# A change to a kernel

A Trainium2 kernel in raw Bass. Each change is traced through the code before it is run; then its result is given, and at the end why.

## The inputs

The reference program's inputs, by name, type and shape:

~~~text
x: float32 [4, 512, 512]
ctx_512: float32 [4, 512, 128]
mask_SxS2_bk1: bool [512, 512]
mask_BxS2_bf0: bool [4, 512]
g_xattn: float32 [1]
g_ffn: float32 [1]
L0_xattn_Wq: float32 [128, 128]
L0_xattn_bq: float32 [128]
L0_xattn_Wk: float32 [128, 128]
L0_xattn_bk: float32 [128]
L0_ffn_Wg: float32 [8, 512]
L0_ffn_W1: float32 [8, 256, 512]
L0_ffn_W2: float32 [8, 512, 256]
L0_ffn_W3: float32 [8, 256, 512]
L0_ffn_bias: float32 [8]
~~~

## The kernel

This version passes the check below. Parts that the changes do not touch are left out, as marked.

~~~python
from contextlib import ExitStack
import concourse.bass as bass
from concourse import mybir
F32 = mybir.dt.float32
F32R = mybir.dt.float32r
BF16 = mybir.dt.bfloat16
U8 = mybir.dt.uint8
I32 = mybir.dt.int32
U32 = mybir.dt.uint32
ALU = mybir.AluOpType
ACT = mybir.ActivationFunctionType
AX_X = mybir.AxisListType.X
ds = bass.ds
P = 128
EPS = 1e-5
MASKED = -1e30
LOWEST = -1e29
SCRATCH = 2048
SPARE = 2 * P
def flamingo_routed_block(nc, x, ctx_t, wqk_t, bqk, gains_bias, attn_mask, key_mask, wg_t, w13, w2, out):
    B, S, D = x.shape
    E = w13.shape[1]
    KC = D // P
    NT = S // P
    TOK = B * S
    TILES = TOK // P
    FC = w2.shape[2] // D
    F = FC * P
    W13 = KC * 2 * F
    W2 = FC * D
    REGION = TOK
    LIST = 2 * TILES + E - 1
    XR = 6
    XG = 3
    GROUPS = (7, 4, 5)
    START = (0, 7, 11)
    END = (7, 11, 16)
    MOST = max(GROUPS)
    SEGMENTS = (7, 8, LIST - 15)
    FIRST = (0, 7, 15, LIST)
    READY = (7, 11, TILES)
    UNITS = 3 * E
    PIECE = W13 // 2
    SPLITS = (1, 1, 2, 2, 1, 2, 1, 2, 1, 1, 1, 2, 1, 1, 2, 1)
    LO_BY_POOL = (0, 1, 2, 4, 6, 7, 9, 10)
    LOADS = {0: (2,), 1: (3,), 2: (4,), 4: (5,), 5: (6,), 6: (7,), 7: (8,), 8: (9, 10, 11), 9: (12,), 10: (13,), 11: (14,),
             12: (15,)}
    SCATTERS = {9: (0, 0, 3), 10: (0, 3, 6), 11: (0, 6, 10), 12: (0, 10, 14)}
    LATE_SCATTERS = {0: (1, 6, 8), 4: (2, 0, 2), 5: (2, 2, 3), 6: (2, 3, 5), 7: (2, 5, 6), 8: (2, 6, 8), 9: (2, 8, 9),
                     10: (2, 9, 10)}
    SPINS = 5
    SLOT_SEMS = 16
    ROWS = (E - 1) * REGION + LIST * P
    RPP = ROWS // P
    assert (B, S, D, E, FC) == (4, 512, 512, 8, 2) and ROWS % P == 0
    with ExitStack() as ctx:
        def sb(name, shape, dt=F32):
            return ctx.enter_context(nc.sbuf_tensor(name, shape, dt))
        def psum(name):
            return ctx.enter_context(nc.psum_tensor(name, [P, 512], F32))
        def sem(name):
            return ctx.enter_context(nc.semaphore(name))
        ctx.enter_context(nc.allow_low_precision(reason="sums of small whole numbers"))
        xn_rows = nc.dram_tensor("xn_rows", [TOK + SPARE, D], F32)
        table = nc.dram_tensor("slot_table", [ROWS, 2], I32)
        w13_hi = sb("w13_hi", [P, E * W13], F32R)
        w13_lo = sb("w13_lo", [P, E * W13], F32R)
        w2_hi = sb("w2_hi", [P, E * W2], F32R)
        w2_lo = sb("w2_lo", [P, E * W2], F32R)
        rows = sb("rows", [P, 2 * XG, D])
        xg = rows[:, 0:XG]
        y = rows[:, XG:XG + 2]
        gate = rows[:, XG + 2].rearrange("p (r s) -> p r s", r=2)
        xt_hi = sb("xt_hi", [P, 2, KC, P], F32R)
        xt_lo = sb("xt_lo", [P, 2, KC, P], F32R)
        gt_hi = sb("gt_hi", [P, F], F32R)
        gt_lo = sb("gt_lo", [P, F], F32R)
        slot = sb("slot", [P, LIST, 2], I32)
        first_phase = w2_hi[:].bitcast(F32)
        def early(first, n):
            return first_phase[:, first * D:(first + n) * D]
        zero_rows = early(0, 1)
        attn_u8 = early(1, 1).bitcast(U8).rearrange("p (t s) -> p t s", t=NT)
        slot_number = early(2, 1)[:, 0:RPP].bitcast(I32)
        key_u8 = early(2, 1)[0:B, 2 * P:2 * P + S // 4].bitcast(U8)
        table_start = early(3, 1)[:, 0:2 * RPP].bitcast(I32).rearrange("p (i c) -> p i c", c=2)
        ctx_sb = early(6, 1)
        q_sb = early(7, 1)
# ... lines 89 to 98 left out
        earlier = sb("earlier", [P, P], BF16)
        ones = sb("ones", [P, P], BF16)
        before = sb("before", [P, E, E], BF16)
        minus_half = sb("minus_half", [P, NT])
        choice = sb("choice", [P, 2, E], I32)
        region_start = sb("region_start", [P, E], I32)
        tile_edge = sb("tile_edge", [P, TILES + 1], I32)
        position = sb("position", [P, LIST], I32)
        ones_row = sb("ones_row", [P, E])
        bn1 = sb("bn1", [P, NT, 6])
# ... lines 109 to 115 left out
        rgain = sb("rgain", [P, NT])
        sum2 = sb("sum2", [P, NT])
        nmean2 = sb("nmean2", [P, NT])
        sqsum2 = sb("sqsum2", [P, NT])
        tg = sb("tg", [P, 2])
        half_gain = sb("half_gain", [P, 1])
        sig = sb("sig", [P, MOST, E])
        sc = sb("sc", [P, MOST, E])
        compared = sb("compared", [P, 2, MOST, E, E], BF16)
        rank = sb("rank", [P, MOST, E])
        chosen = sb("chosen", [P, TILES, E], BF16)
        chosen_sum = sb("chosen_sum", [P, E], BF16)
        wsum = sb("wsum", [P, MOST])
        wrec = sb("wrec", [P, MOST])
        wts = sb("wts", [P, MOST, E])
        slots_all = sc
        is_choice = sb("is_choice", [P, MOST, 2, E])
        parts = sb("parts", [P, MOST, 2, E])
        slot_index = sb("slot_index", [P, 2, MOST, 2], U32)
        entry = sb("entry", [P, TILES, 2, 2], I32)
        used = sb("used", [P, len(SEGMENTS), E])
        compared_f32 = compared[:].rearrange("p c t e f -> p (c t e f)").bitcast(F32)
        full_tiles = compared_f32[:, 0:E * TILES].rearrange("p (e t) -> p e t", e=E)
        passed = compared_f32[:, 0:SEGMENTS[-1] * (E - 1)].rearrange("p (i e) -> p i e", e=E - 1)
        small = [compared_f32[:, 200 + 8 * n:208 + 8 * n] for n in range(5)]
        n_tiles, unused, tiles_up_to, taken = small[0:4]
        row_step = small[4][:, 0:E - 1]
        first_row = compared_f32[:, 240:240 + SEGMENTS[-1]]
        row_sum = compared_f32[:, 280:280 + SEGMENTS[-1]]
        list_expert = sb("list_expert", [P, LIST], I32)
        list_row = sb("list_row", [P, LIST], I32)
        list_landed = sb("list_landed", [P, LIST], I32)
        landed_base = sb("landed_base", [P, LIST + 1], I32)
        bank = [psum(f"bank{i}") for i in range(8)]
        ps_s = bank[0:2]
        ps_neg, ps_t, ps_early, ps_q, ps_k, ps_l = bank[2:]
        ps_pos = (ps_early[:, 0:(MOST + 1) * E], ps_neg[:, 0:(MOST + 1) * E], ps_l[:, 2 * P:2 * P + (MOST + 1) * E])
# ... lines 153 to 168 left out
        s_entry_out = [sem(f"s_entry_out{g}") for g in range(len(GROUPS))]
        s_slot_in = [sem(f"s_slot_in{r}") for r in range(SLOT_SEMS)]
        s_xg_in = [sem(f"s_xg_in{r}") for r in range(XG)]
        s_add = [sem(f"s_add{r}") for r in range(2)]
        s_set = sem("s_set")
        s_const = sem("s_const")
        s_numbers = sem("s_numbers")
        s_ident_bf = sem("s_ident_bf")
        s_table_start = sem("s_table_start")
# ... lines 178 to 207 left out
        s_wt = sem("s_wt")
        s_slots = sem("s_slots")
        s_ls = sem("s_ls")
        s_list = sem("s_list")
        s_xlo = sem("s_xlo")
        s_gate = sem("s_gate")
        s_gated = sem("s_gated")
        s_gt = sem("s_gt")
        s_proj = sem("s_proj")
        s_scores = sem("s_scores")
        s_neg = sem("s_neg")
        s_xpose = sem("s_xpose")
        s_logits = sem("s_logits")
        s_pos = sem("s_pos")
        s_x = sem("s_x")
        s_h = sem("s_h")
        s_g = sem("s_g")
        s_o = sem("s_o")
        RT = 6
        WT = 8
        LS = 14
        CONSTS = 13
        EXPERTS_LISTED = (1, 4, 7)
        ROWS_LISTED = (2, 5, 8)
        LANDED_LISTED = (3, 6, 9)
        def segment(i):
            return sum(i >= first for first in FIRST[1:-1])
        def group_ending(tile):
            return END.index(tile + 1) if tile + 1 in END else None
        def units_in(step):
            done = sum(SPLITS[:step])
            return range(done, done + SPLITS[step])
        def raw(unit):
            first, n = (w13_lo, unit) if unit < 2 * E else (w2_lo, unit - 2 * E)
            return first[:, n * PIECE:(n + 1) * PIECE].bitcast(F32)
        def high(unit):
            first, n = (w13_hi, unit) if unit < 2 * E else (w2_hi, unit - 2 * E)
            return first[:, n * PIECE:(n + 1) * PIECE]
        def low(unit):
            first, n = (w13_lo, unit) if unit < 2 * E else (w2_lo, unit - 2 * E)
            return first[:, n * PIECE:(n + 1) * PIECE]
        def lo_by_dve(unit):
            return unit not in LO_BY_POOL
        def x_row(tile):
            return rows[:, (tile + 2) % XR]
        def normed_row(tile):
            if tile == TILES - 1:
                return x_row(TILES - 3)
            return early(15, 1) if tile % 2 == 0 else early(13, 1)
        def normed_columns(tile):
            row = x_row(TILES - 2) if tile == TILES - 1 else early(12, 1)
            return row.rearrange("p (k s) -> p k s", k=KC)
        block = ctx.enter_context(nc.Block())
        @block.sync
        def _(sp):
            def load_ctx(b):
                if b > 0:
                    sp.wait_ge(s_proj, 2 * b)
                sp.dma_start(ctx_sb[:], ctx_t[b]).then_inc(s_ctx_in, 16)
            def load_x(tile):
                b, t = divmod(tile, NT)
                sp.dma_start(x_row(tile), x[b, t * P:(t + 1) * P, :]).then_inc(s_x_in[tile % XR], 16)
            def store_x1(tile):
                sp.wait_ge(s_x1, tile + 1)
                sp.dma_start(out[SPARE + tile * P:SPARE + (tile + 1) * P, :], x_row(tile)).then_inc(s_x1_out[tile % XR], 16)
            def store_xn(tile):
                sp.wait_ge(s_xn, tile + 1)
                sp.dma_start(xn_rows[SPARE + tile * P:SPARE + (tile + 1) * P, :], normed_row(tile)).then_inc(s_xn_out[tile % 2], 16)
            def reuse_x(tile):
                sp.wait_ge(s_x1_out[tile % XR], 16 * (tile // XR + 1))
                load_x(tile + XR)
            def load_slots(i):
                if i >= SLOT_SEMS:
                    sp.wait_ge(s_slot_in[i % SLOT_SEMS], 16 * (i // SLOT_SEMS))
                if i >= FIRST[2] + 4:
                    sp.wait_ge(s_x, i - 8)
                row = sp.value_load(list_row[0:1, i:i + 1], min_val=0, max_val=ROWS - P)
                sp.dma_start(slot[:, i, :], table[ds(row, P), :]).then_inc(s_slot_in[i % SLOT_SEMS], 16)
            def listed(k):
                sp.wait_ge(s_list, ROWS_LISTED[k])
                for g, n in enumerate(GROUPS):
                    if END[g] <= READY[k]:
                        sp.wait_ge(s_entry_out[g], 16 * 2 * n)
            sp.dma_start(wqk_sb[:], wqk_t).then_inc(s_wqk_in, 16)
            load_ctx(0)
            load_x(0)
            sp.dma_start(bqk_sb[:], bqk).then_inc(s_bqk_in, 16)
            sp.dma_start(key_u8, key_mask).then_inc(s_key_in, 16)
            load_x(1)
            sp.dma_start(gb_sb[:], gains_bias.partition_broadcast(P)).then_inc(s_gains_in, 16)
            for tile in range(2, XR):
                load_x(tile)
            sp.dma_start(wg_sb[:], wg_t).then_inc(s_wg_in, 16)
            load_ctx(1)
            sp.wait_ge(s_set, 1)
            for first in range(0, SPARE, P):
                sp.dma_start(xn_rows[first:first + P, :], zero_rows).then_inc(s_start_out, 16)
                sp.dma_start(out[first:first + P, :], zero_rows).then_inc(s_start_out, 16)
            sp.wait_ge(s_table_start, 2)
            sp.dma_start(table[:].rearrange("(p i) c -> p (i c)", p=P),
                         table_start.rearrange("p i c -> p (i c)")).then_inc(s_start_out, 16)
            for step in range(TILES + 2):
                if 2 <= step:
                    store_xn(step - 2)
                if 2 <= step and step - 2 + XR < TILES:
                    reuse_x(step - 2)
                if step == TILES - 1:
                    listed(0)
                    for i in range(4):
                        load_slots(i)
                if 1 <= step <= TILES:
                    store_x1(step - 1)
                if step % NT == 3 and step // NT + 2 < B:
                    load_ctx(step // NT + 2)
                if step == TILES - 1:
                    for i in range(4, FIRST[1]):
                        load_slots(i)
            for k in (1, 2):
# ... lines 326 to 329 left out
        def _(pool):
            def row_scales(step):
# ... lines 332 to 334 left out
                if last:
                    pool.wait_ge(s_sq, step)
                    pool.tensor_scalar(variances[:, ring, 1:2], sqsum2[:, (step - 1) % NT:(step - 1) % NT + 1], 1.0 / D, EPS,
                                       ALU.mult, ALU.add).then_inc(s_ve2, 1)
                if first:
                    pool.wait_ge(s_mv1, step + 3)
                    pool.tensor_scalar(variances[:, ring, 0:1], mv1[:, ring, 1:2], EPS, float(P), ALU.add,
                                       ALU.mult).then_inc(s_ve1, 1)
                    pool.wait_ge(s_ve1, step + 3)
                if last:
# ... lines 345 to 347 left out
            def row_done(tile):
                pool.wait_ge(s_xn, tile + 1)
                pool.wait_ge(s_x1_out[tile % XR], 16 * (tile // XR + 1))
            def normed(tile):
                col = slice(tile % NT, tile % NT + 1)
                if tile == TILES - 1:
                    row_done(TILES - 3)
                elif tile >= 2:
                    pool.wait_ge(s_xpose, tile - 1)
                    pool.wait_ge(s_xn_out[tile % 2], 16 * (tile // 2))
                pool.wait_ge(s_rstd, tile + 4)
                pool.tensor_scalar(normed_row(tile), x_row(tile), nmean2[:, col], rstds[:, (tile + 3) % NT, 1:2],
                                   ALU.add, ALU.mult).then_inc(s_xn, 1)
            def split_lo(unit):
                pool.wait_ge(s_hi, unit + 1)
                pool.tensor_tensor(low(unit), raw(unit), high(unit).bitcast(F32), ALU.subtract).then_inc(s_lo_pool, 1)
            def enter_slots(g, first, last):
                pool.wait_ge(s_slots, 2 * g + 2)
                if g == 0:
                    pool.wait_ge(s_start_out, 80)
                for t, c in ((n // 2, n % 2) for n in range(first, last)):
                    pool.indirect_dma_start(
                        out=table[:, :], out_offset=bass.IndirectOffsetOnAxis(ap=slot_index[:, g % 2, t, c:c + 1], axis=0),
                        in_=entry[:, START[g] + t, c, :], in_offset=None).then_inc(s_entry_out[g], 16)
            def gather(i):
                if i in FIRST:
                    for r in range(2):
                        pool.wait_ge(s_xn_out[r], 16 * len(range(r, READY[segment(i)], 2)))
                pool.wait_ge(s_slot_in[i % SLOT_SEMS], 16 * (i // SLOT_SEMS + 1))
                if i >= XG:
                    pool.wait_ge(s_x, i - XG + 1)
                else:
                    row_done(TILES - XR + i)
                pool.indirect_dma_start(
                    out=xg[:, i % XG, :], out_offset=None, in_=xn_rows[0:SPARE + P * READY[segment(i)], :],
                    in_offset=bass.IndirectOffsetOnAxis(ap=slot[:, i, 0:1].bitcast(U32), axis=0),
                ).then_inc(s_xg_in[i % XG], 16)
            def add_rows(i):
# ... lines 386 to 388 left out
                if i >= 3:
                    pool.wait_ge(s_list, LANDED_LISTED[segment(i)])
                    landed = pool.value_load(list_landed[0:1, i:i + 1], min_val=16, max_val=16 * LIST)
                pool.wait_ge(s_y, i + 1)
                if i >= 2:
                    pool.wait_ge(s_add[i % 2], 16 * (i // 2))
                if i >= 3:
                    pool.wait_ge(s_add[(i - 1) % 2], landed)
                elif i > 0:
                    pool.wait_ge(s_add[(i - 1) % 2], 16)
                pool.indirect_dma_start(
                    out=out[0:SPARE + P * READY[segment(i)], :],
                    out_offset=bass.IndirectOffsetOnAxis(ap=slot[:, i, 0:1].bitcast(U32), axis=0),
                    in_=y[:, i % 2, :], in_offset=None, compute_op=ALU.add).then_inc(s_add[i % 2], 16)
            pool.memset(zero_rows, 0.0).then_inc(s_set, 1)
            pool.memset(ident[:], 0.0).then_inc(s_set, 1)
            pool.memset(earlier[:], 1.0).then_inc(s_set, 1)
            pool.memset(before[:], 1.0).then_inc(s_set, 1)
            pool.iota(slot_number, pattern=[[1, RPP]], base=0, channel_multiplier=RPP).then_inc(s_numbers, 1)
            pool.memset(table_start[:, :, 1], 0).then_inc(s_table_start, 1)
            pool.wait_ge(s_set, 4)
            pool.affine_select(out=ident[:], in_=ident[:], compare_op=ALU.not_equal, fill=1.0, base=0,
                               pattern=[[-1, P]], channel_multiplier=1).then_inc(s_const, 1)
            pool.memset(minus_half[:], -0.5).then_inc(s_const, 1)
            pool.affine_select(out=earlier[:], in_=earlier[:], compare_op=ALU.is_gt, fill=0.0, base=0,
                               pattern=[[1, P]], channel_multiplier=-1).then_inc(s_const, 1)
            pool.affine_select(out=before[:], in_=before[:], compare_op=ALU.is_gt, fill=0.0, base=0,
                               pattern=[[1, E], [-1, E]], channel_multiplier=0).then_inc(s_const, 1)
            pool.memset(ones[:], 1.0).then_inc(s_const, 1)
            pool.memset(ones_row[:], 1.0).then_inc(s_const, 1)
            pool.memset(used[:, 0, :], 0.0).then_inc(s_const, 1)
            pool.iota(entry[:], pattern=[[P, TILES], [0, 4]], base=SPARE, channel_multiplier=1).then_inc(s_const, 1)
            pool.iota(choice[:], pattern=[[1, 2], [0, E]], base=0, channel_multiplier=0).then_inc(s_const, 1)
            pool.iota(region_start[:], pattern=[[REGION, E]], base=0, channel_multiplier=0).then_inc(s_const, 1)
            pool.iota(tile_edge[:], pattern=[[P, TILES + 1]], base=0, channel_multiplier=0).then_inc(s_const, 1)
            pool.iota(landed_base[:], pattern=[[16, (LIST + 1) // 2], [0, 2]], base=0,
                      channel_multiplier=0).then_inc(s_const, 1)
            pool.iota(position[:], pattern=[[1, LIST]], base=0, channel_multiplier=0).then_inc(s_const, 1)
            pool.wait_ge(s_const, CONSTS)
            row_scales(-2)
            row_scales(-1)
            for step in range(TILES):
                row_scales(step)
                if step >= 1:
                    normed(step - 1)
                    for unit in units_in(step - 1):
                        if unit in LO_BY_POOL:
                            split_lo(unit)
                if step in SCATTERS:
                    enter_slots(*SCATTERS[step])
# ... lines 439 to 456 left out
        def _(act):
            def project(b):
                for i, (bank_, to) in enumerate(((ps_q, q_sb), (ps_k, k_sb))):
                    act.wait_ge(s_proj, 2 * b + i + 1)
                    if b > 0 and i == 0:
                        act.wait_ge(s_scores, b * NT)
                    act.activation(to, bank_[:], ACT.Identity, bias=bqk_sb[:, i:i + 1]).then_inc(s_qk, 1)
            def exponentials(tile):
                t = tile % NT
                act.wait_ge(s_nb, tile + 1)
                act.activation(ps_s[tile % 2][:], prob, ACT.Exp, bias=nbias[:, t:t + 1],
                               scale=rstds[:, t, 0:1], accum_out=prob_sum[:, t:t + 1]).then_inc(s_exp, 1)
            def squares(tile):
                t = tile % NT
                act.wait_ge(s_nmean, tile + 1)
                act.activation(ps_s[tile % 2][:], x_row(tile), ACT.Square, bias=nmean2[:, t:t + 1],
                               accum_out=sqsum2[:, t:t + 1]).then_inc(s_sq, 1)
            def transposed(tile):
                act.wait_ge(s_xpose, tile + 1)
                if tile >= 1:
                    act.wait_ge(s_logits, tile)
                if tile == TILES - 1:
                    row_done(TILES - 2)
                act.copy(normed_columns(tile).rearrange("p k s -> p (k s)"), ps_t[:]).then_inc(s_xt, 1)
# ... lines 481 to 502 left out
            def router_tanh(g):
                n = GROUPS[g]
                act.wait_ge(s_logits, END[g])
                if g > 0:
                    act.wait_ge(s_wt, WT * g)
                act.activation(sig[:, 0:n].rearrange("p t e -> p (t e)"), ps_l[:, 0:n * E], ACT.Tanh,
                               scale=0.5).then_inc(s_lt, 1)
            def gathered_hi(i):
                act.wait_ge(s_x, i + 1)
                if i >= 2:
                    act.wait_ge(s_h, i - 1)
                act.copy(xt_hi[:, i % 2].rearrange("p k s -> p (k s)"), ps_x[i % 2][:]).then_inc(s_xhi, 1)
            def hidden_tanh(i):
                act.wait_ge(s_h, i + 1)
                if i >= 2:
                    act.wait_ge(s_g, i - 1)
                elif i == 0:
                    row_done(TILES - 1)
                act.activation(gate[:, i % 2, :], ps_h[i % 2][:, 0:F], ACT.Tanh, scale=0.5).then_inc(s_th, 1)
            def weighted_rows(i):
                act.wait_ge(s_o, i + 1)
                if i >= 2:
                    act.wait_ge(s_add[i % 2], 16 * (i // 2))
                else:
                    row_done(TILES - 3 + i)
                    if i == 0:
                        act.wait_ge(s_xpose, TILES)
                        act.wait_ge(s_xn_out[1], 16 * (TILES // 2))
                    else:
                        act.wait_ge(s_logits, TILES)
                act.activation(y[:, i % 2, :], ps_o[i % 2][:], ACT.Copy, scale=slot[:, i, 1:2].bitcast(F32)).then_inc(s_y, 1)
            def row_done(tile):
                act.wait_ge(s_xn, tile + 1)
                act.wait_ge(s_x1_out[tile % XR], 16 * (tile // XR + 1))
            def load_weights(n):
                e = n % E
                to, of, width = (w13_lo, w13, W13) if n < E else (w2_lo, w2, W2)
                act.dma_start(to[:, e * width:(e + 1) * width].bitcast(F32), of[:, e, :]).then_inc(s_w_in[e], 16)
# ... lines 541 to 553 left out
            for step in range(TILES):
# ... lines 555 to 560 left out
                if step == END[0] + 1:
                    router_tanh(0)
                elif step == END[1] + 1:
                    router_tanh(1)
                squares(step)
# ... lines 566 to 571 left out
            transposed(TILES - 2)
            split_hi(UNITS - 2)
            gathered_hi(0)
            transposed(TILES - 1)
            gathered_hi(1)
            split_hi(UNITS - 1)
            for i in range(LIST):
                hidden_tanh(i)
# ... lines 580 to 587 left out
        def _(dve):
            def first_stats(tile):
                col = slice(tile % NT, tile % NT + 1)
                dve.wait_ge(s_x_in[tile % XR], 16 * (tile // XR + 1))
                dve.bn_stats(bn1[:, tile % NT, :], x_row(tile)).then_inc(s_bn1, 1)
                dve.wait_ge(s_bn1, tile + 1)
                dve.bn_aggr(mv1[:, tile % NT, :], bn1[:, tile % NT, :]).then_inc(s_mv1, 1)
            def scores(tile):
                t = tile % NT
                dve.wait_ge(s_scores, tile + 1)
                dve.scalar_tensor_tensor(out=prob, in0=x_row(tile), scalar=mv1[:, t, 0:1],
                                         in1=ps_s[tile % 2][:], op0=ALU.subtract, op1=ALU.mult).then_inc(s_z, 1)
                dve.wait_ge(s_z, tile + 1)
                dve.wait_ge(s_neg, tile + 1)
                dve.tensor_tensor_reduce(prob, prob, ps_neg[:], 1.0, LOWEST, ALU.add,
                                         ALU.max, zmax[:, t:t + 1]).then_inc(s_zmax, 1)
            def score_bias(tile):
                t = tile % NT
                dve.wait_ge(s_zmax, tile + 1)
                dve.wait_ge(s_rstd, tile + 1)
                dve.tensor_scalar(nbias[:, t:t + 1], zmax[:, t:t + 1], rstds[:, t, 0:1], -1.0, ALU.mult,
                                  ALU.mult).then_inc(s_nb, 1)
            def residual(tile):
                t = tile % NT
                col = slice(t, t + 1)
                row = x_row(tile)
                dve.wait_ge(s_exp, tile + 1)
                dve.reciprocal(rden[:, col], prob_sum[:, col]).then_inc(s_rden, 1)
                dve.wait_ge(s_rden, tile + 1)
                dve.tensor_scalar(rgain[:, col], rden[:, col], tg[:, 0:1], None, ALU.mult).then_inc(s_rgain, 1)
                dve.wait_ge(s_rgain, tile + 1)
                dve.scalar_tensor_tensor(out=row, in0=ps_s[tile % 2][:], scalar=rgain[:, col], in1=row, op0=ALU.mult,
                                         op1=ALU.add, accum_out=sum2[:, col]).then_inc(s_x1, 1)
                dve.wait_ge(s_x1, tile + 1)
                dve.tensor_scalar(nmean2[:, col], sum2[:, col], -1.0 / D, None, ALU.mult).then_inc(s_nmean, 1)
            def rank_step(g, step, instruction):
                instruction.then_inc(s_rt, 1)
                dve.wait_ge(s_rt, RT * g + step)
            def router_ranks(g):
                n = GROUPS[g]
                full = [P, n, E, E]
                gate_bias = gb_sb[:, 2:2 + E].unsqueeze(1).to_broadcast([P, n, E])
                other = sc[:, 0:n].unsqueeze(2).to_broadcast(full)
                own = sc[:, 0:n].unsqueeze(3).to_broadcast(full)
                above = compared[:, 0, 0:n]
                ties = compared[:, 1, 0:n]
                dve.wait_ge(s_lt, g + 1)
                if g > 0:
                    dve.wait_ge(s_slots, 2 * g)
                rank_step(g, 1, dve.tensor_scalar(sig[:, 0:n], sig[:, 0:n], 0.5, 0.5, ALU.mult, ALU.add))
                rank_step(g, 2, dve.tensor_tensor(sc[:, 0:n], sig[:, 0:n], gate_bias, ALU.add))
                dve.tensor_tensor(above, other, own, ALU.is_gt).then_inc(s_rt, 1)
                rank_step(g, 4, dve.tensor_tensor(ties, other, own, ALU.is_equal))
                rank_step(g, 5, dve.tensor_tensor(ties, ties, before[:].unsqueeze(1).to_broadcast(full), ALU.mult))
                rank_step(g, 6, dve.tensor_tensor(above, above, ties, ALU.add))
                dve.tensor_reduce(rank[:, 0:n], above, AX_X, ALU.add).then_inc(s_chosen, 1)
                dve.wait_ge(s_chosen, 3 * g + 1)
                dve.tensor_scalar(chosen[:, START[g]:END[g], :], rank[:, 0:n], 2.0, None, ALU.is_lt).then_inc(s_chosen, 1)
                if g > 0:
                    dve.wait_ge(s_pos, g)
                    dve.tensor_reduce(chosen_sum[:], chosen[:, 0:START[g], :].rearrange("p t e -> p e t"), AX_X,
                                      ALU.add).then_inc(s_chosen, 1)
                else:
                    dve.memset(chosen_sum[:], 0.0).then_inc(s_chosen, 1)
            def weight_step(g, step, instruction):
                instruction.then_inc(s_wt, 1)
                dve.wait_ge(s_wt, WT * g + step)
            def router_weights(g):
                n = GROUPS[g]
                both = [P, n, 2, E]
                weight_step(g, 1, dve.scalar_tensor_tensor(out=wts[:, 0:n], in0=rank[:, 0:n], scalar=2.0, in1=sig[:, 0:n],
                                                           op0=ALU.is_lt, op1=ALU.mult))
                weight_step(g, 2, dve.tensor_reduce(wsum[:, 0:n], wts[:, 0:n], AX_X, ALU.add))
                weight_step(g, 3, dve.reciprocal(wrec[:, 0:n], wsum[:, 0:n]))
                dve.scalar_tensor_tensor(out=wts[:, 0:n], in0=wts[:, 0:n], scalar=half_gain[:],
                                         in1=wrec[:, 0:n].unsqueeze(2).to_broadcast([P, n, E]), op0=ALU.mult,
                                         op1=ALU.mult).then_inc(s_wt, 1)
                weight_step(g, 5, dve.tensor_tensor(is_choice[:, 0:n], rank[:, 0:n].unsqueeze(2).to_broadcast(both),
                                                    choice[:].unsqueeze(1).to_broadcast(both), ALU.is_equal))
                weight_step(g, 6, dve.tensor_tensor(parts[:, 0:n], is_choice[:, 0:n],
                                                    wts[:, 0:n].unsqueeze(2).to_broadcast(both), ALU.mult))
                dve.tensor_reduce(entry[:, START[g]:END[g], :, 1].bitcast(F32), parts[:, 0:n], AX_X,
                                  ALU.add).then_inc(s_slots, 1)
            one = slice(0, 1)
            def list_step(k, step, instruction):
                instruction.then_inc(s_ls, 1)
                dve.wait_ge(s_ls, LS * k + step)
            def router_slots(g):
                n = GROUPS[g]
                last = g == len(GROUPS) - 1
                counts = ps_pos[g][one, n * E:(n + 1) * E].unsqueeze(2).to_broadcast([1, E, TILES])
                edges = tile_edge[one, 0:TILES] if last else tile_edge[one, 1:TILES + 1]
                dve.wait_ge(s_pos, g + 1)
                weight_step(g, 7, dve.tensor_tensor(slots_all[:, 0:n],
                                                    ps_pos[g][:, 0:n * E].rearrange("p (t e) -> p t e", t=n),
                                                    region_start[:].unsqueeze(1).to_broadcast([P, n, E]), ALU.add))
                if END[g] in READY:
                    list_step(READY.index(END[g]), 1,
                              dve.tensor_tensor(full_tiles[one], counts, edges.unsqueeze(1).to_broadcast([1, E, TILES]),
                                                ALU.is_gt if last else ALU.is_ge))
                dve.wait_ge(s_slots, 2 * g + 1)
                weight_step(g, 8, dve.tensor_tensor(parts[:, 0:n], is_choice[:, 0:n],
                                                    slots_all[:, 0:n].unsqueeze(2).to_broadcast([P, n, 2, E]), ALU.mult))
                if g >= 2:
                    dve.wait_ge(s_entry_out[g - 2], 16 * 2 * GROUPS[g - 2])
                dve.tensor_reduce(slot_index[:, g % 2, 0:n], parts[:, 0:n], AX_X, ALU.add).then_inc(s_slots, 1)
            def list_tiles(k):
                n, first = SEGMENTS[k], FIRST[k]
                tiles = slice(first, first + n)
                each = [1, n, E - 1]
                list_step(k, 2, dve.tensor_reduce(n_tiles[one], full_tiles[one], AX_X, ALU.add))
                list_step(k, 3, dve.tensor_tensor(unused[one], n_tiles[one], used[one, k, :], ALU.subtract))
                list_step(k, 4, dve.tensor_tensor_scan(tiles_up_to[one], ones_row[one], unused[one], 0.0, ALU.mult, ALU.add))
                list_step(k, 5, dve.tensor_tensor(passed[one, 0:n], position[one, 0:n].unsqueeze(2).to_broadcast(each),
                                                  tiles_up_to[one, 0:E - 1].unsqueeze(1).to_broadcast(each), ALU.is_ge))
                dve.tensor_reduce(list_expert[one, tiles], passed[one, 0:n], AX_X, ALU.add).then_inc(s_list, 1)
                list_step(k, 6, dve.tensor_tensor(row_step[one], used[one, k, 1:E], n_tiles[one, 0:E - 1], ALU.subtract))
                list_step(k, 7, dve.tensor_scalar(row_step[one], row_step[one], float(P), float(REGION), ALU.mult, ALU.add))
                dve.wait_ge(s_list, EXPERTS_LISTED[k])
                list_step(k, 8, dve.tensor_tensor(passed[one, 0:n], passed[one, 0:n],
                                                  row_step[one].unsqueeze(1).to_broadcast(each), ALU.mult))
                list_step(k, 9, dve.tensor_scalar(first_row[one, 0:n], position[one, 0:n], used[one, k, 0:1], float(P),
                                                  ALU.add, ALU.mult))
                list_step(k, 10, dve.tensor_reduce(row_sum[one, 0:n], passed[one, 0:n], AX_X, ALU.add))
                dve.tensor_tensor(list_row[one, tiles], row_sum[one, 0:n], first_row[one, 0:n], ALU.add).then_inc(s_list, 1)
                begin = max(first, 1)
                behind, m = slice(begin, first + n), first + n - begin
                dve.wait_ge(s_list, ROWS_LISTED[k])
                list_step(k, 11, dve.tensor_tensor(row_sum[one, 0:m], list_expert[one, behind],
                                                   list_expert[one, begin - 1:first + n - 1], ALU.not_equal))
                dve.scalar_tensor_tensor(out=list_landed[one, behind], in0=row_sum[one, 0:m], scalar=16.0,
                                         in1=landed_base[one, begin - 1:first + n - 1], op0=ALU.mult,
                                         op1=ALU.add).then_inc(s_list, 1)
                if k + 1 < len(SEGMENTS):
                    list_step(k, 12, dve.tensor_scalar(taken[one], tiles_up_to[one], float(n), None, ALU.min))
                    list_step(k, 13, dve.tensor_tensor(used[one, k + 1, :], used[one, k, :], taken[one], ALU.add))
                    list_step(k, 14, dve.tensor_tensor(used[one, k + 1, 1:E], used[one, k + 1, 1:E], taken[one, 0:E - 1],
                                                       ALU.subtract))
            def gathered_lo(i):
                dve.wait_ge(s_xhi, i + 1)
                dve.tensor_tensor(xt_lo[:, i % 2].rearrange("p k s -> p (k s)"), ps_x[i % 2][:],
                                  xt_hi[:, i % 2].rearrange("p k s -> p (k s)").bitcast(F32),
                                  ALU.subtract).then_inc(s_xlo, 1)
            def gate_rows(i):
                dve.wait_ge(s_th, i + 1)
                dve.scalar_tensor_tensor(out=gate[:, i % 2, :], in0=gate[:, i % 2, :], scalar=1.0, in1=ps_h[i % 2][:, 0:F],
                                         op0=ALU.add, op1=ALU.mult).then_inc(s_gate, 1)
                dve.wait_ge(s_gate, i + 1)
                dve.tensor_tensor(gate[:, i % 2, :], gate[:, i % 2, :], ps_h[i % 2][:, F:2 * F], ALU.mult).then_inc(s_gated, 1)
            def gated_transposed(i):
                dve.wait_ge(s_g, i + 1)
                if i > 0:
                    dve.wait_ge(s_o, i)
                dve.tensor_copy(gt_hi[:], ps_g[:, 0:F]).then_inc(s_gt, 1)
                dve.wait_ge(s_gt, 2 * i + 1)
                dve.tensor_tensor(gt_lo[:], ps_g[:, 0:F], gt_hi[:].bitcast(F32), ALU.subtract).then_inc(s_gt, 1)
            def split_lo(unit):
                dve.wait_ge(s_hi, unit + 1)
                dve.tensor_tensor(low(unit), raw(unit), high(unit).bitcast(F32), ALU.subtract).then_inc(s_lo_dve, 1)
            dve.wait_ge(s_numbers, 1)
            dve.tensor_scalar(table_start[:, :, 0], slot_number, SPARE - 1, None,
                              ALU.bitwise_and).then_inc(s_table_start, 1)
            dve.wait_ge(s_key_in, 16)
            dve.tensor_scalar(key_neg, key_u8, MASKED, None, ALU.mult).then_inc(s_key_neg, 1)
            dve.wait_ge(s_const, CONSTS)
            dve.tensor_copy(ident_bf[:], ident[:]).then_inc(s_ident_bf, 1)
# ... lines 754 to 757 left out
            for step in range(TILES):
                scores(step)
                score_bias(step)
                if step == 1:
                    dve.tensor_scalar(half_gain[:], tg[:, 1:2], 0.5, None, ALU.mult).then_inc(s_hg, 1)
                    dve.wait_ge(s_hg, 1)
                if step > 0:
                    for unit in units_in(step - 1):
                        if lo_by_dve(unit):
                            split_lo(unit)
                if step + 3 < TILES:
                    first_stats(step + 3)
                residual(step)
                if step == END[0] + 1:
                    router_ranks(0)
                    router_weights(0)
                elif step == END[0] + 2:
                    router_slots(0)
                    list_tiles(0)
            router_ranks(1)
            router_weights(1)
            gathered_lo(0)
            router_slots(1)
            gathered_lo(1)
            for unit in range(2 * E + 5, UNITS):
                split_lo(unit)
            for i in range(LIST):
                gate_rows(i)
                if i + 2 < LIST:
                    gathered_lo(i + 2)
                gated_transposed(i)
                if i == 0:
                    list_tiles(1)
                elif i == 2:
                    router_ranks(2)
                elif i == 3:
                    router_weights(2)
                    router_slots(2)
                elif i == 4:
                    list_tiles(2)
        @block.tensor
        def _(pe):
            def project(b):
                pe.wait_ge(s_ctx_in, 16 * (b + 1))
                if b > 0:
                    pe.wait_ge(s_qk, 2 * b)
                for i, bank_ in enumerate((ps_q, ps_k)):
                    pe.matmul(bank_[:], wqk_sb[:, i * P:(i + 1) * P], ctx_sb, start=True, stop=True).then_inc(s_proj, 1)
            def scores(tile):
                b, t = divmod(tile, NT)
                pe.wait_ge(s_qk, 2 * b + 2)
                if tile >= 2:
                    pe.wait_ge(s_sq, tile - 1)
                pe.matmul(ps_s[tile % 2][:], q_sb[:, t * P:(t + 1) * P], k_sb, start=True, stop=True).then_inc(s_scores, 1)
            def masks(tile):
                b, t = divmod(tile, NT)
                if tile > 0:
                    pe.wait_ge(s_zmax, tile)
                if b == 0:
                    pe.wait_ge(s_attn_neg, t + 1)
                pe.matmul(ps_neg[:], ident_bf[:], attn_neg[:, t, :], start=True, stop=False)
                pe.matmul(ps_neg[:], ident_bf[0:B, b:b + 1].to_broadcast([B, P]), key_neg, start=False,
                          stop=True).then_inc(s_neg, 1)
            def spin(projected):
                pe.wait_ge(s_qk, 2 * projected)
                for _ in range(SPINS):
                    pe.matmul(ps_q[:], ident_bf[:], attn_neg[:, 0, :], start=True, stop=True)
            def transpose(tile):
                pe.wait_ge(s_xn, tile + 1)
                if tile >= 1:
                    pe.wait_ge(s_xt, tile)
                for k in range(KC):
                    mm = pe.transpose(ps_t[:, k * P:(k + 1) * P], normed_row(tile)[:, k * P:(k + 1) * P], ident[:])
                mm.then_inc(s_xpose, 1)
            def logits(tile):
                g = sum(tile >= end for end in END)
                t = tile - START[g]
                pe.wait_ge(s_xt, tile + 1)
                if t == 0 and g > 0:
                    pe.wait_ge(s_lt, g)
                for k in range(KC):
                    mm = pe.matmul(ps_l[:, t * E:(t + 1) * E], normed_columns(tile)[:, k, :], wg_sb[:, k, :], start=(k == 0),
                                   stop=(k == KC - 1))
                mm.then_inc(s_logits, 1)
            def positions(g):
# ... lines 843 to 845 left out
                pe.wait_ge(s_chosen, 3 * g + 3)
                pe.wait_ge(s_slots, 2 * g)
                if g == 1:
                    pe.wait_ge(s_zmax, TILES)
# ... lines 850 to 861 left out
            def expert(i):
                if i in FIRST:
                    pe.wait_ge(s_list, EXPERTS_LISTED[segment(i)])
                return pe.value_load(list_expert[0:1, i:i + 1], min_val=0, max_val=E - 1)
            def gathered(i):
                pe.wait_ge(s_xg_in[i % XG], 16 * (i // XG + 1))
                if i >= 2:
                    pe.wait_ge(s_xlo, i - 1)
                elif i == 1:
                    pe.wait_ge(s_qk, 2 * B)
                else:
                    pe.wait_ge(s_slots, 2)
                    pe.wait_ge(s_ls, 1)
                for k in range(KC):
                    mm = pe.transpose(ps_x[i % 2][:, k * P:(k + 1) * P], xg[:, i % XG, k * P:(k + 1) * P], ident[:])
                mm.then_inc(s_x, 1)
            def hidden(i, e):
# ... lines 879 to 883 left out
                for k in range(KC):
                    hi = w13_hi[:, ds(e * W13 + k * 2 * F, 2 * F)]
                    lo = w13_lo[:, ds(e * W13 + k * 2 * F, 2 * F)]
                    pe.matmul(ps_h[i % 2][:], xt_hi[:, i % 2, k, :], hi, start=(k == 0), stop=False)
                    pe.matmul(ps_h[i % 2][:], xt_hi[:, i % 2, k, :], lo, start=False, stop=False)
                    mm = pe.matmul(ps_h[i % 2][:], xt_lo[:, i % 2, k, :], hi, start=False, stop=(k == KC - 1))
                mm.then_inc(s_h, 1)
            def gate_transpose(i):
                pe.wait_ge(s_gated, i + 1)
                if i > 0:
                    pe.wait_ge(s_gt, 2 * i)
                else:
                    pe.wait_ge(s_slots, 4)
                for c in range(FC):
                    mm = pe.transpose(ps_g[:, c * P:(c + 1) * P], gate[:, i % 2, c * P:(c + 1) * P], ident[:])
                mm.then_inc(s_g, 1)
            def output(i, e):
                pe.wait_ge(s_gt, 2 * i + 2)
                if i >= 2:
                    pe.wait_ge(s_y, i - 1)
                elif i == 1:
                    pe.wait_ge(s_xt, TILES)
                else:
                    pe.wait_ge(s_lo_dve, sum(lo_by_dve(unit) for unit in range(UNITS)))
                for c in range(FC):
                    cols = slice(c * P, (c + 1) * P)
                    hi = w2_hi[:, ds(e * W2 + c * D, D)]
                    lo = w2_lo[:, ds(e * W2 + c * D, D)]
                    pe.matmul(ps_o[i % 2][:], gt_hi[:, cols], hi, start=(c == 0), stop=False)
                    pe.matmul(ps_o[i % 2][:], gt_hi[:, cols], lo, start=False, stop=False)
# ... lines 914 to 945 left out
            pe.wait_ge(s_lo_dve, sum(lo_by_dve(unit) for unit in range(2 * E)))
            last, e = None, expert(0)
            for i in range(LIST):
                hidden(i, e)
# ... lines 950 to 967 left out
def kernel(x, ctx_512, mask_SxS2_bk1, mask_BxS2_bf0, g_xattn, g_ffn, L0_xattn_Wq, L0_xattn_bq, L0_xattn_Wk,
# ... lines 969 to 973 left out
    B, S, D = x.shape
    E, F, _ = L0_ffn_W1.shape
    fc, kc = F // P, D // P
    def hidden_layout(w):
        return np.asarray(w).reshape(E, F, kc, P).transpose(3, 0, 2, 1)
# ... lines 979 to 994 left out
    ins = [nc.dram_tensor(n, a.shape, mybir.dt.from_np(a.dtype), kind="ExternalInput").ap()
           for n, a in arrays.items()]
    out = nc.dram_tensor("out", (B * S + SPARE, D), F32, kind="ExternalOutput").ap()
# ... lines 998 to 1001 left out
~~~

## The check

Each version is built for the chip and then run in the instruction-level simulator with its race detector on. The run must end, and the outputs must be finite and agree with the reference within bounds. A version can fail by a data race, a semaphore race, a deadlock, NaN or inf, wrong values, a read of memory that it has not written, or a refusal by the build. The simulator fills memory that was never written with NaN and refuses most reads of bytes that still belong to an earlier tile. The race detector takes semaphore waits and drains, with what follows from them, as order. Queue order serves between TensorE's matmuls and transposes, except in the row-tile case below; on another engine it does not order a compute instruction's write after an earlier compute instruction's read, whatever the distance. It also counts as data races, when nothing orders them, two engines on one PSUM bank and 32-partition quadrant, reads included; two matmuls from different row tiles of one tiling mode into one bank and quadrant; and two Pool instructions in which different Q7 cores both read or both write the same 16 partitions, the cores being counted from each operand's start partition. A wait on an engine's compute instruction covers its earlier compute instructions. Most reads of SBUF or PSUM bytes last written under another tensor's name are refused, padding included.

## Change 1, to the kernel above

~~~diff
--- before.py
+++ after.py
@@ -63,6 +63,7 @@
         ctx.enter_context(nc.allow_low_precision(reason="sums of small whole numbers"))
         xn_rows = nc.dram_tensor("xn_rows", [TOK + SPARE, D], F32)
         table = nc.dram_tensor("slot_table", [ROWS, 2], I32)
+        by_place = table[:].rearrange("(p i) c -> p i c", p=P)
         w13_hi = sb("w13_hi", [P, E * W13], F32R)
         w13_lo = sb("w13_lo", [P, E * W13], F32R)
         w2_hi = sb("w2_hi", [P, E * W2], F32R)
@@ -131,6 +132,8 @@
         slots_all = sc
         is_choice = sb("is_choice", [P, MOST, 2, E])
         parts = sb("parts", [P, MOST, 2, E])
+        slot_of, place = rank[:, :, 0:2].bitcast(I32), rank[:, :, 2:4].bitcast(I32)
+        by_tile = rank[:, :, 4:6]
         slot_index = sb("slot_index", [P, 2, MOST, 2], U32)
         entry = sb("entry", [P, TILES, 2, 2], I32)
         used = sb("used", [P, len(SEGMENTS), E])
@@ -224,7 +227,7 @@
         s_g = sem("s_g")
         s_o = sem("s_o")
         RT = 6
-        WT = 8
+        WT = 11
         LS = 14
         CONSTS = 13
         EXPERTS_LISTED = (1, 4, 7)
@@ -281,8 +284,8 @@
                     sp.wait_ge(s_slot_in[i % SLOT_SEMS], 16 * (i // SLOT_SEMS))
                 if i >= FIRST[2] + 4:
                     sp.wait_ge(s_x, i - 8)
-                row = sp.value_load(list_row[0:1, i:i + 1], min_val=0, max_val=ROWS - P)
-                sp.dma_start(slot[:, i, :], table[ds(row, P), :]).then_inc(s_slot_in[i % SLOT_SEMS], 16)
+                column = sp.value_load(list_row[0:1, i:i + 1], min_val=0, max_val=RPP - 1)
+                sp.dma_start(slot[:, i, :], by_place[:, ds(column, 1), :].rearrange("p i c -> p (i c)")).then_inc(s_slot_in[i % SLOT_SEMS], 16)
             def listed(k):
                 sp.wait_ge(s_list, ROWS_LISTED[k])
                 for g, n in enumerate(GROUPS):
@@ -304,7 +307,7 @@
                 sp.dma_start(xn_rows[first:first + P, :], zero_rows).then_inc(s_start_out, 16)
                 sp.dma_start(out[first:first + P, :], zero_rows).then_inc(s_start_out, 16)
             sp.wait_ge(s_table_start, 2)
-            sp.dma_start(table[:].rearrange("(p i) c -> p (i c)", p=P),
+            sp.dma_start(by_place.rearrange("p i c -> p (i c)"),
                          table_start.rearrange("p i c -> p (i c)")).then_inc(s_start_out, 16)
             for step in range(TILES + 2):
                 if 2 <= step:
@@ -690,7 +693,11 @@
                                                     slots_all[:, 0:n].unsqueeze(2).to_broadcast([P, n, 2, E]), ALU.mult))
                 if g >= 2:
                     dve.wait_ge(s_entry_out[g - 2], 16 * 2 * GROUPS[g - 2])
-                dve.tensor_reduce(slot_index[:, g % 2, 0:n], parts[:, 0:n], AX_X, ALU.add).then_inc(s_slots, 1)
+                weight_step(g, 9, dve.tensor_reduce(slot_of[:, 0:n], parts[:, 0:n], AX_X, ALU.add))
+                weight_step(g, 10, dve.tensor_scalar(place[:, 0:n], slot_of[:, 0:n], P - 1, None, ALU.bitwise_and))
+                weight_step(g, 11, dve.scalar_tensor_tensor(out=by_tile[:, 0:n], in0=place[:, 0:n], scalar=float(P * RPP - 1),
+                                                            in1=slot_of[:, 0:n], op0=ALU.mult, op1=ALU.add))
+                dve.tensor_scalar(slot_index[:, g % 2, 0:n], by_tile[:, 0:n], 1.0 / P, None, ALU.mult).then_inc(s_slots, 1)
             def list_tiles(k):
                 n, first = SEGMENTS[k], FIRST[k]
                 tiles = slice(first, first + n)
@@ -702,12 +709,12 @@
                                                   tiles_up_to[one, 0:E - 1].unsqueeze(1).to_broadcast(each), ALU.is_ge))
                 dve.tensor_reduce(list_expert[one, tiles], passed[one, 0:n], AX_X, ALU.add).then_inc(s_list, 1)
                 list_step(k, 6, dve.tensor_tensor(row_step[one], used[one, k, 1:E], n_tiles[one, 0:E - 1], ALU.subtract))
-                list_step(k, 7, dve.tensor_scalar(row_step[one], row_step[one], float(P), float(REGION), ALU.mult, ALU.add))
+                list_step(k, 7, dve.tensor_scalar(row_step[one], row_step[one], float(REGION // P), None, ALU.add))
                 dve.wait_ge(s_list, EXPERTS_LISTED[k])
                 list_step(k, 8, dve.tensor_tensor(passed[one, 0:n], passed[one, 0:n],
                                                   row_step[one].unsqueeze(1).to_broadcast(each), ALU.mult))
-                list_step(k, 9, dve.tensor_scalar(first_row[one, 0:n], position[one, 0:n], used[one, k, 0:1], float(P),
-                                                  ALU.add, ALU.mult))
+                list_step(k, 9, dve.tensor_scalar(first_row[one, 0:n], position[one, 0:n], used[one, k, 0:1], None,
+                                                  ALU.add))
                 list_step(k, 10, dve.tensor_reduce(row_sum[one, 0:n], passed[one, 0:n], AX_X, ALU.add))
                 dve.tensor_tensor(list_row[one, tiles], row_sum[one, 0:n], first_row[one, 0:n], ALU.add).then_inc(s_list, 1)
                 begin = max(first, 1)
@@ -776,19 +783,20 @@
                     list_tiles(0)
             router_ranks(1)
             router_weights(1)
+            split_lo(2 * E + 5)
+            split_lo(2 * E + 6)
             gathered_lo(0)
             router_slots(1)
             gathered_lo(1)
-            for unit in range(2 * E + 5, UNITS):
-                split_lo(unit)
+            list_tiles(1)
             for i in range(LIST):
                 gate_rows(i)
                 if i + 2 < LIST:
                     gathered_lo(i + 2)
+                if i == 0:
+                    split_lo(2 * E + 7)
                 gated_transposed(i)
-                if i == 0:
-                    list_tiles(1)
-                elif i == 2:
+                if i == 2:
                     router_ranks(2)
                 elif i == 3:
                     router_weights(2)
~~~

### Trace

1. The hunks, in diff order.
 - `by_place`: a view of DRAM `table` as [128, 151, 2].
 - `slot_of`, `place` (I32) and `by_tile` (F32): columns 0:2, 2:4 and 4:6 of `rank`.
 - `WT` goes from 8 to 11, the `s_wt` stride.
 - `load_slots`: reads one column of `by_place` instead of 128 consecutive rows.
 - Table initialisation: the same destination, written through the view.
 - `router_slots`: the one reduce becomes a reduce, an AND, a multiply-add and a scale by 1/P.
 - `list_tiles` steps 7 and 9: results in tiles instead of rows.
 - DVE tail: `split_lo(21)` and `split_lo(22)` come before `gathered_lo(0)`, `list_tiles(1)` before the expert loop, and `split_lo(23)` inside trip 0.

2. Sizes. ROWS = 7·2048 + 39·128 = 19328 and RPP = 151. The new column is `list_row`, equal to expert·16 + tile. Its largest value is 7·16 + 38 = 150 = RPP − 1, so the bound in `value_load` holds. Step 7 adds 16 per expert passed and step 9 gives position + used[0]. Both are the old formulas divided by 128.

3. Does the scatter index match? For slot s, place = s & 127 and `by_tile` = place·19327 + s = 128·(place·151 + (s >> 7)). The largest is about 128·19327 = 2,473,856, below 2^24, the limit the Trainium skill's VectorE page gives for exact integers in fp32. Multiplying by 1/128 is exact. The index is place·151 + column, which is what `by_place` reads.

4. Operand legality. `bitwise_and` has I32 input and output with an integer immediate, the same form as the `table_start` instruction. The shapes are [P, n, 2] throughout. The multiply-add takes two I32 SBUF tensors starting at partition 0 and an immediate. The source column is in DRAM, so its middle step is not a partition step. Its size-1 `i` merges with `c`.

5. Are the `rank` bytes free? The last reader in `router_weights` is step 5, followed by its own wait. The reduce writes `slot_of` after `weight_step(g, 8, ...)`. The next group writes `rank` after `dve.wait_ge(s_slots, 2 * g)`, which is the increment of the new last instruction of group g−1. Steps 9, 10 and 11 each wait before the next read. That closes both directions.

6. `s_wt` per group: steps 1, 2, 3, the plain increment 4, then 5 to 11, giving 11. `router_tanh` waits `WT * g`, and `s_slots` still gains 2 per group. `slot_index` for g = 2 is written after `dve.wait_ge(s_entry_out[g - 2], ...)`, which now precedes the whole chain. Closed. Part of `positions` is left out; its printed waits are unaffected.

7. Could the DVE tail deadlock? `split_lo(22)` needs `s_hi` 23, from `split_hi(UNITS - 2)`, issued before `gathered_hi(0)` on ScalarE and after `transposed(14)`, which needs nothing from `gathered_lo`. `split_lo(23)` needs `s_hi` 24, issued before `hidden_tanh(0)`. `output(0)` waits for all DVE splits, and `split_lo(23)` comes before `gated_transposed(0)`, whose wait is on `s_g`, not `s_o`, at i = 0. The step loop covers units 0 to 20 (SPLITS[:15] sums to 21), so no unit is lost. No cycle.

8. `list_tiles(1)` earlier: `full_tiles` comes from `router_slots(1)` step 1, so `s_ls` goes 15, 16, and so on. Nothing else in trip 0 wrote `compared`, and `router_ranks(2)` still follows at i = 2. Closed.

9. Initial table contents. Row r holds r & 255, a spare row of `out`, with weight 0. Are they distinct within one new tile? Its rows are 151p + c. 151 is odd, so 128 values of p give 128 residues mod 256. One scatter-add therefore has no repeated destination.

10. Are they distinct between two consecutive tiles? In the old layout tile t held rows r to r+127 and tile t+1 held r+128 to r+255, so mod 256 the halves never met; `SPARE = 2 * P` provides exactly this. In the new layout they meet where 151(p − p') ≡ 1 mod 256. 151·39 = 5889 = 23·256 + 1, so p = p' + 39. Columns c and c+1 share at least 89 spare rows.

11. Can such adds be in flight together? `list_landed[i]` is `landed_base[i−1]` = 16·((i−1)//2), plus 16 only where the expert changes. For i = 38 with an unchanged expert the value is 16·18 = 288 on `s_add[1]`; add 37 brings it to 304. Hence add 37 need not have landed. The other wait, `s_add[0]` ≥ 16·19, covers add 36. `s_y` for 38 rests on `weighted_rows(38)`, which waits for add 36 as well. Nothing printed orders add 37 before add 38. Lines 386 to 388 of `add_rows` are left out and are not guessed at.

12. Do consecutive same-expert tiles with spare entries exist? Assignments total 4096 = 32 tiles, and the tiles used are the sum of rounded-up counts, 39 only in the extreme case. Ordinary routing gives about 35 to 37. The remaining positions pass all seven thresholds, so `list_expert` is 7, and their columns run on in region 7 with only initial entries. Two untouched tiles in a row, or expert 7's partial last tile followed by an untouched one, then share spare rows. Earlier same-expert pairs are safe: the first of each is full and tokens are distinct.

13. Effect. Both DMAs are `compute_op=ALU.add` into `out`. The Trainium skill's DMA page says nothing holds the bytes between an accumulate's read and its write, that DMAs through the same engine are not ordered, and that the earlier semaphore must be awaited. The added values are zero into spare rows, so values would probably stay right, but the accesses are unordered.

14. Gathers from `xn_rows` with the shared indices only read. The column load follows `s_entry_out` through `listed`, as before.

15. Weighing. Arithmetic, counters, aliasing and tail order close. The remaining fault is the overlap of spare rows between neighbouring unused tiles of expert 7, present on any routing that leaves a couple of list positions unused. The expected first failure is a data race in DRAM `out` between consecutive scatter-adds near the end of the list.

Verdict before the run: it fails with a data race (chance of passing: 14 in 100).

### Result

The version failed with a data race.

~~~text
RaceCondition: Single-core race (core 0)
READ(out) without proper synchronization with prior op WRITE(out) that updates s_add1 to 304, but this READ only waited on s_add1 >= 288. Both are SDMA packets (numbered per (queue, engine) ring, over the whole run, in the order their producers registered them): prior is packet #108 on SWDGE queue 0 (qPoolDynamic) engine 1; current is packet #109 on SWDGE queue 0 (qPoolDynamic) engine 0: different SDMA engines of one queue, and nothing but a waited semaphore orders packets across engines. Remedy: wait the earlier DMA's semaphore before issuing the later one, or keep every packet of one destina [cut]
Prior Instruction I-1884 :  PL DMACopy out=[dt.float32@out_set:[[512, 2304], [1, 512]]] in=[dt.float32@rows_set+2048:[[3072, 128], [1, 512]], dt.uint32@slot_set+74:[[78, 128], [1, 1]], R[Pool_last_index_1882]] queue=qPoolDynamic mode=Copy oob_is_err=True cce_op=AluOpType.add single_packet=False ant_dge_precooked=False  update:S[s_add1]+=16
Current Instruction I-1900 :  PL DMACopy out=[dt.float32@out_set:[[512, 2304], [1, 512]]] in=[dt.float32@rows_set+1536:[[3072, 128], [1, 512]], dt.uint32@slot_set+76:[[78, 128], [1, 1]], R[Pool_last_index_1898]] queue=qPoolDynamic mode=Copy oob_is_err=True cce_op=AluOpType.add single_packet=False ant_dge_precooked=False  update:S[s_add0]+=16
~~~

## Trying a fix

Steps 10 to 12 found it. The prior write is add 37 (I-1884, `slot_set+74`, `s_add1` to 304). The racing read is add 38 (I-1900, `slot_set+76`), which waited only for 288. The `slot_number` iota must give neighbouring columns disjoint spare rows.

~~~diff
--- before.py
+++ after.py
@@ -408,5 +408,5 @@
             pool.memset(earlier[:], 1.0).then_inc(s_set, 1)
             pool.memset(before[:], 1.0).then_inc(s_set, 1)
-            pool.iota(slot_number, pattern=[[1, RPP]], base=0, channel_multiplier=RPP).then_inc(s_numbers, 1)
+            pool.iota(slot_number, pattern=[[P, RPP]], base=0, channel_multiplier=1).then_inc(s_numbers, 1)
             pool.memset(table_start[:, :, 1], 0).then_inc(s_table_start, 1)
             pool.wait_ge(s_set, 4)
~~~

Entry (p, i) now starts as (p + 128·i) & 255. One column holds 128 distinct spare rows, and columns i and i+1 hold opposite halves of `SPARE`. Adds 37 and 38 then touch disjoint rows, and adds two apart are already ordered by `s_add`. The largest number is 127 + 128·150 = 19327, and no count or space changes. The race was at the last add, so little remains for it to hide beyond the final values. Chance of passing: 91 in 100.

The patched version passed the check.

The run confirms that the new start values cure the race; the patched version was not run on a chip. Neighbouring columns name opposite halves of the spare rows, so adds 37 and 38 no longer touch common bytes. No wait is added, and the column layout, the four-instruction index chain and the reordered DVE tail all stay. Nothing is given up. The iota was not the only place to mend: a wait in `add_rows` for every previous add would also end the race, but it would order adds of disjoint rows as well.

## Why change 1 failed

Sharing a queue does not order packets across engines; a waited semaphore does, as the Trainium skill's DMA page also says. Before the change, opposite halves of the spare rows let neighbouring adds go unordered.

On a chip the accumulates would also be unordered, but the code shows that both add zero (weight 0, zero rows) to zero spare rows. A lost add changes nothing, so only the checker objects (not run).

The trace in hindsight. The verdict before the run was right. Steps 10 and 11 decided it and hold, with step 12 supplying the unused positions. Step 11 set aside the unprinted start of `add_rows`; the message settles that nothing there orders add 37 before add 38. Step 12's "about 35 to 37" was an estimate, which the run did not measure. Step 6 left `positions` partly open; the patched version keeps that code and the new counters, so nothing there fails the check.

To carry over. When a table's layout changes from rows to columns, recompute the filler entries under the new indexing, and check which neighbouring scatter-adds may be in flight together against the rows that those fillers name.
